# A change to a kernel

A Trainium2 kernel in raw Bass. Each change is traced through the code before it is run; then its result is given, and at the end why.

## The inputs

From the reference program:

~~~python
kernel_name = 'mk_recurrent_d1_jaxref_r4_1ce301'
~~~

The reference program's inputs, by name, type and shape:

~~~text
L0_attn_x: float32 [2, 2048, 256]
L0_attn_W_qkv: float32 [768, 256]
L0_attn_W_proj: float32 [256, 256]
L0_attn_b_proj: float32 [256]
L0_attn_ln_gamma: float32 [256]
L0_attn_ln_beta: float32 [256]
L0_attn_spatial_centers: float32 [256, 2]
L0_ffn_wqkv: float32 [2, 256, 1536]
L0_ffn_q_scale: float32 [2, 64]
L0_ffn_k_scale: float32 [2, 64]
L0_ffn_wo: float32 [2, 512, 256]
L0_ffn_ln_g: float32 [2, 256]
L0_ffn_ln_b: float32 [2, 256]
L0_ffn_w1: float32 [2, 256, 1364]
L0_ffn_b1: float32 [2, 1364]
L0_ffn_w2: float32 [2, 682, 256]
L0_ffn_b2: float32 [2, 256]
~~~

## The kernel

This version passes the check below. Parts that the changes do not touch are left out, as marked.

~~~python
from contextlib import ExitStack
import numpy as np
import concourse.bass as bass
from concourse import mybir
P = 128
F32 = mybir.dt.float32
BF16 = mybir.dt.bfloat16
ALU = mybir.AluOpType
ACT = mybir.ActivationFunctionType
AX = mybir.AxisListType
RMAX = bass.bass_isa.ReduceOp.max
BANK = 512
B, N, D = 2, 2048, 256
T = B * N
HEADS, HD = 16, 16
# ... lines 16 to 18 left out
CHUNK = 512
NCHUNK = T // CHUNK
JT = CHUNK // P
NMB = 2 * D // P
QC = N // CHUNK
KB = N // P
STEPS = B * QC * KB
GROUPS = B * QC
# ... lines 27 to 31 left out
LEAD = KB + 5
MSTEP = 13
PRING = 16
SRING = 3
ST_USES = STEPS + GROUPS
PAIRS = STEPS // 2
PV_USES = KB // 4 * 2
PVH = GROUPS * PV_USES
VW = 32
LAYERS = 2
WINDOW = 128
NWIN = N // WINDOW
LH, LD = 8, 64
INNER = LH * LD
PAIR = P // LD
NPAIR = LH // PAIR
# ... lines 48 to 53 left out
ITEMS = LAYERS * B
# ... lines 55 to 58 left out
HALF = CHUNK // 2
SUMS_STEP = 6
FIRST_STEP = 9
def build(nc, x, wqkT, wvT, wpT, b_proj, gamma, beta, centers, centersT, wqkv, qk_gain, qk_gain_swapped, rotary,
          wo, ln_gain, ln_bias, w1, b1, w2, b2, out):
    xT_dram = nc.dram_tensor("xT_scratch", (2, P, T), F32, kind="Internal").ap()
    q_dram = nc.dram_tensor("q_parts", (HEADS, PARTS * HD, T), BF16, kind="Internal").ap()
    k_dram = nc.dram_tensor("k_parts", (HEADS, PARTS * HD, T), BF16, kind="Internal").ap()
    res_dram = nc.dram_tensor("res_scratch", (T, D), F32, kind="Internal").ap()
    acc_dram = nc.dram_tensor("acc_scratch", (B, HEADS, P, N), F32, kind="Internal").ap()
    with ExitStack() as top:
        def sem(name):
            return top.enter_context(nc.semaphore(name))
# ... lines 72 to 76 left out
        wqkv_sb = keep("wqkv_sb", [P, LAYERS, 2, 3 * INNER], F32)
        w1_sb = keep("w1_sb", [P, LAYERS, 2, 2 * HB * HP], F32)
        w2_sb = keep("w2_sb", [HP, LAYERS, HB, D], F32)
        wp_sb = keep("wp_sb", [P, 2, D], F32)
        b1_sb = keep("b1_sb", [HP, LAYERS, 2 * HB], F32)
        b2_sb = keep("b2_sb", [P, LAYERS, 2], F32)
        lng_sb = keep("lng_sb", [P, LAYERS, 2], F32)
        lnb_sb = keep("lnb_sb", [P, LAYERS, 2], F32)
        gains = keep("gains", [P, LAYERS, 4, LD], F32)
# ... lines 86 to 104 left out
        xnT = phase1.enter_context(nc.sbuf_tensor("xnT", [P, 2, 2, CHUNK], F32))
# ... lines 106 to 110 left out
        rest = phase1.enter_context(nc.sbuf_tensor("rest", [P, NMB, CHUNK], F32))
        parts = phase1.enter_context(nc.sbuf_tensor("parts", [P, NMB, PARTS, CHUNK], BF16))
        phase1.close()
        q_aug = sb("q_aug", [P, B, N], BF16)
        k_aug = sb("k_aug", [P, B, N], BF16)
        v_cur = sb("v_cur", [P, B, KB, VW], F32)
        probs = sb("probs", [P, PRING, CHUNK], F32)
        acc_sb = sb("acc_sb", [P, CHUNK], F32)
        pair_max = sb("pair_max", [P, QC, 2], F32)
        row_max = sb("row_max", [P, QC], F32)
        shift = sb("shift", [P, QC, SHIFT_ROWS], BF16)
# ... lines 122 to 125 left out
        tables = fb("tables", [P, 4, LD])
        tab = fb("tab", [P, LAYERS, 4, LD])
# ... lines 128 to 131 left out
        xT = fb("xT", [P, LAYERS, B, 2, 1 + WINDOW])
        x1T = fb("x1T", [P, LAYERS, B, 2, 1 + WINDOW])
        kT = fb("kT", [P, LAYERS, B, NPAIR, 2 * WINDOW])
        vw = fb("vw", [P, LAYERS, B, 2, INNER])
# ... lines 136 to 161 left out
        wo_sb = fb("wo_sb", [P, LAYERS, NPAIR, D])
# ... lines 163 to 193 left out
        aug_loaded = [sem(f"aug_loaded{b}") for b in range(B)]
        v_copied = sem("v_copied")
        st_ready = sem("st_ready")
        smax_ready = sem("smax_ready")
        smax_read = sem("smax_read")
        max_step = sem("max_step")
        shift_ready = sem("shift_ready")
        shift_saved = sem("shift_saved")
        prob_ready = sem("prob_ready")
        bias_done = sem("bias_done")
        pv_done = sem("pv_done")
        acc_saved = sem("acc_saved")
        acc_stored = sem("acc_stored")
        phase1_end = sem("phase1_end")
# ... lines 208 to 213 stand in the diff
        final_in = [sem(f"final_in{b}") for b in range(B)]
        qk_ready = sem("qk_ready")
        v_ready = sem("v_ready")
        squares_done = sem("squares_done")
        norm_sums = sem("norm_sums")
        inv_norms = sem("inv_norms")
        q_crossed = sem("q_crossed")
        k_crossed = sem("k_crossed")
        k_added = sem("k_added")
        q_turned = sem("q_turned")
        k_turned = sem("k_turned")
        qT_done = sem("qT_done")
# ... lines 226 to 276 left out
        def parts_of(k):
            return (k // B) % LAYERS, k % B
# ... lines 279 to 286 left out
            return range(first, first + LH // 2)
        def is_final(k):
            return k % ITEMS >= ITEMS - B
        def final_of(i, k):
            return i * B + k % B
        def items(engine):
            yield 0, 0, True
            with engine.Fori(0, NWIN - 1) as i:
                for k in range(1, ITEMS + 1):
                    yield i, k, True
            for k in range(1, ITEMS):
                yield NWIN - 1, k, k < ITEMS - 1
# ... lines 299 to 310 stand in the diff
            sp.dma_start(wv_sb[:], wvT.rearrange("(k p) e -> p k e", p=P)).then_inc(consts_in, 16)
            sp.dma_start(gamma_sb[:], gamma.partition_broadcast(P)).then_inc(consts_in, 16)
            sp.dma_start(beta_sb[:], beta.partition_broadcast(P)).then_inc(consts_in, 16)
            sp.dma_start(bproj_sb[:], b_proj.partition_broadcast(P)).then_inc(consts_in, 16)
            sp.dma_start(crow[:], centersT.partition_broadcast(P)).then_inc(dist_in, 16)
            sp.dma_start(ccol[1:P, 0, :], centers[0:P - 1, :]).then_inc(dist_in, 16)
            sp.dma_start(ccol[0:1, 0, :], centers[0:1, :]).then_inc(dist_in, 16)
            sp.dma_start(ccol[:, 1, :], centers[P - 1:2 * P - 1, :]).then_inc(dist_in, 16)
            sp.dma_start(ccol[:, 2, :], centers[PTS - 1, :].partition_broadcast(P)).then_inc(dist_in, 16)
            xv = x.rearrange("b (c j p) d -> (b c) p j d", p=P, j=JT)
            def load(c, half):
                sp.dma_start(x_in[:, half], xv[c]).then_inc(x_loaded[half], 16)
            load(0, 0)
            load(1, 1)
            for u in range(2):
                nc.sync.sem_inc(xT_stored[u], 16)
            for mb in range(NMB):
                nc.sync.sem_inc(parts_stored[mb], 16 * PARTS)
            nc.sync.sem_inc(res_stored, 16)
            with nc.sync.Fori(0, NCHUNK // 2) as it:
                for u in range(2):
                    c = it * 2 + u
                    after_next = nc.sync.snap((c + 2) % NCHUNK)
                    token = nc.sync.snap(c * CHUNK)
                    sp.wait_ge(xn_ready, c + 1)
                    sp.dma_start(x_in[:, u], xv[bass.ds(after_next, 1)][0]).then_inc(x_loaded[u], 16)
                    sp.wait_ge(part3, c * NMB + 1)
                    sp.wait_ge(xnT_ready, c + 2)
                    sp.dma_start(xT_dram[:, :, bass.ds(token, CHUNK)].rearrange("k p t -> p k t"),
                                 xnT[:, u]).then_inc(xT_stored[u], 16)
                    for mb in range(NMB):
# ... lines 342 to 344 left out
                        dst = (q_dram if mb < 2 else k_dram)[heads:heads + P // HD, :, bass.ds(token, CHUNK)]
# ... lines 346 to 349 left out
                    sp.dma_start(res_dram[bass.ds(token, CHUNK), :].rearrange("(j p) d -> p j d", p=P),
# ... lines 351 to 358 left out
            nc.sync.sem_inc(phase1_end, 1)
            sp.wait_ge(phase1_end, 5)
            def load_aug(h, b):
                for dram, aug, first, single in ((q_dram, q_aug, 0, 0), (k_dram, k_aug, 1, 2)):
                    src = dram[bass.ds(h, 1), :, b * N:(b + 1) * N][0]
                    for row, part, n in ((0, first, 2), (2, single, 1), (3, 0, 3)):
                        sp.dma_start(aug[row * HD:(row + n) * HD, b, :],
                                     src[part * HD:(part + n) * HD]).then_inc(aug_loaded[b], 16)
            load_aug(0, 0)
            sp.dma_start(wqkv_sb[:], wqkv.rearrange("l (k p) e -> p l k e", p=P)).then_inc(ff_weights, 16)
            sp.dma_start(w1_sb[:], w1.rearrange("l (k p) e -> p l k e", p=P)).then_inc(ff_weights, 16)
            sp.dma_start(w2_sb[:], w2.rearrange("l (j p) e -> p l j e", p=HP)).then_inc(ff_weights, 16)
            sp.dma_start(wp_sb[:], wpT.rearrange("(k p) e -> p k e", p=P)).then_inc(ff_weights, 16)
            sp.dma_start(b1_sb[:], b1).then_inc(ff_weights, 16)
            sp.dma_start(b2_sb[:], b2).then_inc(ff_weights, 16)
            sp.dma_start(lng_sb[:], ln_gain).then_inc(ff_weights, 16)
            sp.dma_start(lnb_sb[:], ln_bias).then_inc(ff_weights, 16)
            for k, src in ((0, qk_gain), (1, qk_gain_swapped)):
                for l in range(LAYERS):
                    sp.dma_start(gains[:, l, k::2, :], src[l].partition_broadcast(P)).then_inc(ff_weights, 16)
# ... lines 379 to 407 stand in the diff
                    src = src.rearrange("h (g s d) t -> h g s d t", g=4, s=2)
                    for s_ in range(2):
                        for g in range(4):
                            sp.dma_start(heads_win[:, b, s_, f, g, :], src[:, g, s_]).then_inc(heads_in[b], 16)
            def load_finals(i):
                for b in range(B):
                    sp.wait_ge(result_stored[b], i * 16 + 16)
                    sp.dma_start(x_win[:, b], x[b, bass.ds(i * WINDOW, WINDOW), :]).then_inc(final_in[b], 16)
                    sp.dma_start(res_win[:, b], res_dram[bass.ds(i * WINDOW + b * N, WINDOW), :]).then_inc(final_in[b], 16)
            def store(i, b):
# ... lines 418 to 426 stand in the diff
                after = nc.sync.snap(i + 1)
                later = nc.sync.snap((i + 2) % NWIN)
                load_finals(i)
                for b in range(B):
                    sp.wait_ge(x_carried, at(i, b) + ITEMS)
                    load_window(after, b)
                for b in range(B):
                    sp.wait_ge(heads_ready, i * B + (b + 1))
                    load_heads(after, b)
                    if b == B - 1:
                        sp.wait_ge(tab_ready, i * LAYERS + 2 * LAYERS)
                        sp.dma_start(tables[:], rotary[bass.ds(later, 1)][0]).then_inc(tables_in, 16)
# ... lines 439 to 442 left out
            for b in range(B):
                sp.wait_ge(result_stored[b], 16 * (NWIN + 1))
                sp.wait_ge(final_in[b], 32 * NWIN)
                sp.wait_ge(x_window[b], 16 * NWIN)
                sp.wait_ge(heads_in[b], 16 * 16 * NWIN)
            sp.wait_ge(tables_in, 16 * (NWIN + 1))
        @block.gpsimd
        def _(pool):
# ... lines 451 to 458 left out
            with nc.gpsimd.Fori(0, NCHUNK) as c:
# ... lines 460 to 465 left out
                nc.gpsimd.tensor_tensor(xn2[:], xn2[:], gamma_sb[:].unsqueeze(1).to_broadcast([P, JT, D]),
                                        ALU.mult).then_inc(res_step, 1)
# ... lines 468 to 470 left out
            nc.gpsimd.sem_inc(phase1_end, 1)
# ... lines 472 to 475 left out
            pool.wait_ge(v_copied, 2)
            pool.wait_ge(v_saved, NCHUNK + 1)
            pool.wait_ge(bias_ready, 1)
            with nc.gpsimd.Fori(0, HEADS) as h:
                pool.wait_ge(pv_done, h * PVH + 1)
                for b in range(B):
                    nc.gpsimd.tensor_copy(v_cur[:, b, :, 0:HD],
                                          v_all[:, b * KB:(b + 1) * KB, bass.ds(h * HD, HD)]).then_inc(v_copied, 1)
                    for kb in range(3):
                        step = b * QC * KB + kb
                        pool.wait_ge(prob_ready, h * STEPS + (step + 2))
                        rows = P if kb < 2 else 1
# ... lines 488 to 497 stand in the diff
            nc.gpsimd.memset(half_power[:], -0.5).then_inc(ff_const, 1)
            nc.gpsimd.memset(one[:], 1.0).then_inc(ff_const, 1)
# ... lines 500 to 523 stand in the diff
                pool.wait_ge(norm_sums, at(i, k, 4 - n, 4))
                nc.gpsimd.tensor_tensor(norm, norm, half_power[:], ALU.pow).then_inc(inv_norms, 1)
            def carry_keys(i, k):
                l, b = parts_of(k)
                pool.wait_ge(scores_done, at(i, k, 2, 2))
                move(kT[:, l, b, :, 0:WINDOW], kT[:, l, b, :, WINDOW:]).then_inc(k_carried, 1)
            def widen_sums(i, k):
                b = k % B
                pool.wait_ge(inv_rows, at(i, k))
                nc.gpsimd.tensor_tensor(oT[:, b].rearrange("p j (r d) -> p (j r) d", d=LD),
                                        row_sums[:, b].unsqueeze(2).to_broadcast([P, LH, LD]),
                                        one[:].unsqueeze(1).to_broadcast([P, LH, LD]), ALU.mult).then_inc(widened, 1)
            def invert_deviation(i, k):
# ... lines 537 to 540 left out
            def carry_inputs(i, k):
                l, b = parts_of(k)
                pool.wait_ge(x1_ready, at(i, k))
                move(xT[:, l, b, :, 0:1], xT[:, l, b, :, WINDOW:]).then_inc(x_carried, 1)
            def carry_values(i, k):
                l, b = parts_of(k)
                pool.wait_ge(o_done, at(i, k))
                move(vw[:, l, b, 0], vw[:, l, b, 1]).then_inc(v_carried, 1)
# ... lines 549 to 552 left out
            def next_table(i, k):
                pool.wait_ge(k_crossed, at(i, k + 1))
                pool.wait_ge(tables_in, i * 16 + (16 * (k // ITEMS) + 32))
                rotary_table(k // B % LAYERS)
# ... lines 557 to 563 left out
                pool.wait_ge(heads_step, f + 1)
                nc.gpsimd.tensor_tensor(parts4[:, :, 0], parts4[:, :, 0], parts4[:, :, 1], ALU.add
                                        ).then_inc(heads_added, 1)
            def gate_branch(i, k):
                b, f = k % B, final_of(i, k)
                pool.wait_ge(tanh_done, f + 1)
                nc.gpsimd.tensor_tensor(silu[:, b], silu[:, b], one[:].to_broadcast([P, D]), ALU.add
                                        ).then_inc(result_step, 1)
                pool.wait_ge(y_kept, f + (1 + B))
                pool.wait_ge(result_step, f * 3 + 1)
                nc.gpsimd.tensor_tensor(silu[:, b], silu[:, b], y_tok[:, b], ALU.mult).then_inc(result_step, 1)
                pool.wait_ge(sum_ready, f + (1 + B))
                pool.wait_ge(result_step, f * 3 + 2)
# ... lines 577 to 585 stand in the diff
            for i, k, more in items(nc.gpsimd):
                widen_sums(i, k)
                if more:
                    invert_norms(i, k + 1, 1)
                invert_deviation(i, k)
                carry_inputs(i, k)
                if more:
                    invert_norms(i, k + 1, 0)
                if not is_final(k):
                    add_heads(i, k)
                carry_hidden(i, k)
                carry_values(i, k)
                if k > 0 and is_final(k - 1):
# ... lines 599 to 608 left out
        def _(act):
            act.wait_ge(dist_step, 5)
            nc.scalar.activation(dist[:], dist[:], ACT.Sqrt).then_inc(dist_sqrt, 1)
            nc.scalar.sem_inc(xnT_ready, 1)
            nc.scalar.sem_inc(v_saved, 1)
# ... lines 614 to 621 left out
            with nc.scalar.Fori(0, NCHUNK // 2) as it:
                for u in range(2):
# ... lines 624 to 637 left out
                    nc.scalar.copy(v_all[:, bass.ds(it * (2 * JT) + u * JT, JT), :],
                                   banks[:, 6:8, :].rearrange("p a (j d) -> p (a j) d", d=D)).then_inc(v_saved, 1)
            act.wait_ge(v_saved, NCHUNK + 1)
            nc.scalar.sem_inc(phase1_end, 1)
            act.wait_ge(phase1_end, 5)
            act.wait_ge(dist_scale, 1)
            nc.scalar.activation(bias_exp[:], dist[:], ACT.Exp, scale=dmax[:, 4:5]).then_inc(dist_exp, 1)
            def save_shift(group, use):
                b, qc = (group // QC) % B, group % QC
                nc.scalar.copy(q_aug[TERM_ROWS:AUG, b, qc * CHUNK:(qc + 1) * CHUNK],
                               banks[TERM_ROWS:AUG, use % SRING, 0:CHUNK // 2].bitcast(BF16)).then_inc(shift_saved, 1)
            def save_sums(h, group):
                act.wait_ge(pv_done, h * PVH + ((group + 1) * PV_USES + 1))
                act.wait_ge(acc_stored, (h * GROUPS + group) * 16 + 16)
                nc.scalar.copy(acc_sb[:], banks[:, 3, :]).then_inc(acc_saved, 1)
            nc.scalar.sem_inc(prob_ready, 1)
# ... lines 654 to 678 stand in the diff
                b = k % B
                act.wait_ge(qk_ready, at(i, k, n + 1, 2))
                nc.scalar.activation(squares[:, b, n], banks[:, lanes(b) + n, :], ACT.Square).then_inc(squares_done, 1)
            def keep_v(i, k):
                l, b = parts_of(k)
                act.wait_ge(v_ready, at(i, k))
                act.wait_ge(v_carried, at(i, k))
                nc.scalar.copy(vw[:, l, b, 1], banks[:, lanes(b) + 2, :]).then_inc(v_kept, 1)
            def keep_q(i, k):
                b = k % B
                act.wait_ge(qT_done, at(i, k))
                nc.scalar.copy(qT[:, b], banks[:, lanes(b) + 3, :]).then_inc(qT_kept, 1)
            def keep_k(i, k):
# ... lines 692 to 694 left out
                nc.scalar.copy(kT[:, l, b, :, WINDOW:],
# ... lines 696 to 765 left out
        def _(dve):
            dve.wait_ge(dist_in, 16 * 5)
            for kb in range(3):
                nc.vector.tensor_scalar(dist[:, kb, :], crow[:, 0, :], ccol[:, kb, 0:1], None, ALU.subtract)
                last = nc.vector.tensor_scalar(dtmp[:, kb, :], crow[:, 1, :], ccol[:, kb, 1:2], None, ALU.subtract)
            last.then_inc(dist_step, 1)
            dve.wait_ge(dist_step, 1)
            nc.vector.tensor_tensor(dist[:], dist[:], dist[:], ALU.mult).then_inc(dist_step, 1)
            nc.vector.tensor_tensor(dtmp[:], dtmp[:], dtmp[:], ALU.mult).then_inc(dist_step, 1)
# ... lines 775 to 780 left out
            nc.vector.tensor_scalar(dmax[:, 3:4], dmax[:, 1:2], DIST_MIN, -BIAS_STRENGTH, ALU.is_gt,
                                    ALU.mult).then_inc(dist_step, 1)
# ... lines 783 to 785 left out
            nc.vector.tensor_tensor(dmax[:, 4:5], dmax[:, 5:6], dmax[:, 3:4], ALU.mult).then_inc(dist_scale, 1)
            def layer_norm(c, n, src, dst, done):
# ... lines 788 to 795 left out
                nc.vector.tensor_tensor(between[:], between[:], between[:], ALU.mult)
                nc.vector.tensor_scalar(mv[:, n, :, 0], total[:, :, 0], 0.5, None, ALU.mult).then_inc(ln_dve[n], 1)
                dve.wait_ge(ln_dve[n], c * 5 + (3))
                nc.vector.scalar_tensor_tensor(between[:], between[:], D / 4.0, total[:, :, 1], ALU.mult,
                                               ALU.add).then_inc(ln_dve[n], 1)
                dve.wait_ge(ln_dve[n], c * 5 + (4))
                nc.vector.tensor_scalar(mv[:, n, :, 1], between[:], 1.0 / D, LN_EPS, ALU.mult, ALU.add
# ... lines 803 to 806 left out
                for j in range(JT):
                    last = nc.vector.tensor_scalar(dst[:, j, :], src[:, j, :], mv[:, n, j, 0:1], rstd[:, n, j:j + 1],
                                                   ALU.subtract, ALU.mult)
                last.then_inc(done, 1)
            nc.vector.sem_inc(rest_ready, NMB)
# ... lines 812 to 815 left out
            with nc.vector.Fori(0, NCHUNK // 2) as it:
# ... lines 817 to 830 left out
            nc.vector.sem_inc(phase1_end, 1)
# ... lines 832 to 837 left out
            def max_pair(before, t):
                q, half = (t // 2) % QC, t % 2
                dve.wait_ge(smax_ready, before + (t + 1))
                nc.vector.tensor_reduce(pair_max[:, q, half:half + 1], banks[:, 4 + 2 * (t % 2):6 + 2 * (t % 2), :],
                                        AX.XY, ALU.max).then_inc(smax_read, 1)
            def split_max(before, group):
                dve.wait_ge(smax_read, before * (PAIRS // GROUPS) + (group + 1) * (PAIRS // GROUPS) + 2)
                if group > 0:
                    dve.wait_ge(shift_saved, before + group)
                nc.vector.tensor_tensor(row_max[:], pair_max[:, :, 0], pair_max[:, :, 1], ALU.max).then_inc(max_step, 1)
                dve.wait_ge(max_step, before * 2 + (2 * group + 1))
                nc.vector.tensor_copy(shift[:, :, 0], row_max[:]).then_inc(max_step, 1)
                dve.wait_ge(max_step, before * 2 + (2 * group + 2))
                nc.vector.tensor_tensor(shift[:, :, 1], row_max[:], shift[:, :, 0], ALU.subtract).then_inc(shift_ready, 1)
            nc.vector.sem_inc(smax_read, 2)
            for t in range(PAIRS // GROUPS):
                max_pair(0, t)
# ... lines 855 to 872 stand in the diff
            H2 = LD // 2
            def cross(i, k, n, crossed_done):
                l, b = parts_of(k)
                if n == 0:
                    dve.wait_ge(tab_ready, i * LAYERS + (LAYERS * (k // ITEMS) + l + 1))
                dve.wait_ge(qk_ready, at(i, k, n + 1, 2))
                qk = banks[:, lanes(b) + n, :].rearrange("p (h d) -> p h d", d=LD)
                cos, sin = tab[:, l, 2 * n, :], tab[:, l, 2 * n + 1, :]
                cr = crossed[:, b, n].rearrange("p (h d) -> p h d", d=LD)
                nc.vector.tensor_tensor(turned[:, b, n].rearrange("p (h d) -> p h d", d=LD), qk,
                                        cos.unsqueeze(1).to_broadcast([P, LH, LD]), ALU.mult)
                for half in range(2):
                    o = slice(half * H2, (half + 1) * H2)
                    s_ = slice((1 - half) * H2, (2 - half) * H2)
                    last = nc.vector.tensor_tensor(cr[:, :, o], qk[:, :, s_],
                                                   sin[:, o].unsqueeze(1).to_broadcast([P, LH, H2]), ALU.mult)
# ... lines 889 to 893 left out
            def turn_k(i, k):
# ... lines 895 to 900 left out
                nc.vector.tensor_tensor(t8, t8, norms[:, b, LH:].unsqueeze(2).to_broadcast([P, LH, LD]),
                                        ALU.mult).then_inc(k_turned, 1)
# ... lines 903 to 908 left out
            def bound_norms(i, k, n):
# ... lines 910 to 912 left out
                nc.vector.tensor_scalar(norm, norm, NORM_MIN * NORM_MIN, 1.0 if n else QK_SCALE ** -2, ALU.max,
                                        ALU.mult).then_inc(norm_sums, 1)
            def largest(i, k, n):
# ... lines 916 to 920 left out
                nc.vector.sem_inc(scores_seen, 1)
# ... lines 922 to 931 left out
            def scale_o(i, k):
# ... lines 933 to 935 left out
                nc.vector.tensor_tensor(oT[:, b], banks[:, lanes(b), :].rearrange("p (j t) -> p j t", t=WINDOW),
                                        oT[:, b], ALU.mult).then_inc(o_kept, 1)
            def add_attention(i, k):
# ... lines 939 to 941 left out
                nc.vector.tensor_tensor(x1T[:, l, b, :, 1:], banks[:, lanes(b) + 1, 0:D]
                                        .rearrange("p (f t) -> p f t", t=WINDOW), xT[:, l, b, :, 1:],
                                        ALU.add).then_inc(x1_ready, 1)
            def normalise(i, k):
# ... lines 946 to 950 left out
                nc.vector.sem_inc(stats_seen, 1)
# ... lines 952 to 955 left out
                nc.vector.tensor_scalar(hn[:, b], h_tok, fmv[:, b, 0:1], fmv[:, b, 1:2],
                                        ALU.subtract, ALU.mult).then_inc(hn_ready, 1)
            def gate(i, k, part):
# ... lines 959 to 961 left out
                for j in range(4 * part, min(4 * part + 4, HB)):
                    last = nc.vector.scalar_tensor_tensor(
                        uT[:, b, j], banks[0:HP, lanes(b) + 2 + j // 4, (j % 4) * P:(j % 4 + 1) * P],
                        b1_sb[:, l, j:j + 1], gated[:, b, j], ALU.add, ALU.mult)
                last.then_inc(u_ready, 1)
            def add_hidden(i, k):
                l, b = parts_of(k)
                dve.wait_ge(w2_done, at(i, k))
                if l < LAYERS - 1:
                    dve.wait_ge(x_carried, at(i, k + B))
                    dst = xT[:, l + 1, b, :, 1:]
# ... lines 973 to 984 left out
            def scale_heads(i, k):
# ... lines 986 to 988 left out
                nc.vector.tensor_tensor(heads_T[:, b], heads_win[:, b, 0, :, 0, :], heads_win[:, b, 1, :, 0, :],
                                        ALU.mult).then_inc(heads_ready, 1)
# ... lines 991 to 1035 left out
        def _(pe):
            pe.wait_ge(pool_const, 2)
            pe.wait_ge(consts_in, 16 * NCONST)
            nc.tensor.sem_inc(xT_done, 1)
            nc.tensor.sem_inc(v_done, 1)
# ... lines 1041 to 1048 left out
            with nc.tensor.Fori(0, NCHUNK // 2) as it:
# ... lines 1050 to 1068 left out
            nc.tensor.sem_inc(phase1_end, 1)
            pe.wait_ge(phase1_end, 5)
            pe.wait_ge(dve_const, 1)
            def max_tile(before, t):
                pair, b, q, kq = t // 2, (t // (QC * KB)) % B, (t // (N // BANK)) % KB, t % (N // BANK)
                if t % 2 == 0:
                    pe.wait_ge(smax_read, before + (pair + 1))
                for m in range(0, P, CT):
                    last = nc.tensor.matmul(banks[m:m + CT, 4 + t % 4, :],
                                            q_aug[0:TERM_ROWS, b, q * P + m:q * P + m + CT],
                                            k_aug[0:TERM_ROWS, b, kq * BANK:(kq + 1) * BANK], start=True, stop=True)
                if t % 2 == 1:
                    last.then_inc(smax_ready, 1)
            def bank_free(h, first_step, use):
                first_use = use_of(first_step)
                if use < first_use + SRING:
                    pe.wait_ge(prob_ready, h * STEPS + (first_step + 1))
                    return
                group, kb = divmod(use - SRING, KB + 1)
                if kb == MSTEP + 1:
                    pe.wait_ge(shift_saved, h * GROUPS + (group + 2))
                else:
                    pe.wait_ge(prob_ready, h * STEPS + (group * KB + kb - (kb > MSTEP) + 2))
            def shift_rows(h, first_step, group, use):
                pe.wait_ge(shift_ready, h * GROUPS + (group + 1))
                bank_free(h, first_step, use)
                for j in range(JT):
                    last = nc.tensor.transpose(
                        banks[TERM_ROWS:AUG, (use - use_of(first_step)) % SRING, j * P // 2:(j + 1) * P // 2].bitcast(BF16),
                        shift[:, j, :], identb[:])
                last.then_inc(st_ready, 1)
            def scores_to_exp(h, first_step, step):
                group, kb, use = step // KB, step % KB, use_of(step)
                b, qc = (group // QC) % B, group % QC
                if kb == 0:
                    pe.wait_ge(shift_saved, h * GROUPS + (group + 1))
                    if group == QC:
                        pe.wait_ge(dve_const, 2)
                bank_free(h, first_step, use)
                for m in range(0, P, CT):
                    last = nc.tensor.matmul(banks[m:m + CT, (use - use_of(first_step)) % SRING, :],
                                            k_aug[0:AUG, b, kb * P + m:kb * P + m + CT],
                                            q_aug[0:AUG, b, qc * CHUNK:(qc + 1) * CHUNK], start=True, stop=True)
                last.then_inc(st_ready, 1)
            def weighted(h, group, first, half):
                b = group // QC
                if first == 0 and half == 0:
                    pe.wait_ge(acc_saved, h * GROUPS + (group + 1))
                    pe.wait_ge(v_copied, h * 2 + (3 + b))
                if half == 0:
                    if group % QC == 0 and first == 0:
                        pe.wait_ge(bias_done, h * 6 + (b * 3 + 3))
                    pe.wait_ge(prob_ready, h * STEPS + (group * KB + first + 5))
                cols = slice(half * HALF, (half + 1) * HALF)
                for g in range(4):
                    last = nc.tensor.matmul(banks[CT * g:CT * g + VW, 3, cols], v_cur[:, b, first + g, :],
                                            probs[:, (group * KB + first + g) % PRING, cols],
                                            start=(first == 0 and half == 0), stop=(first == KB - 4),
                                            skip_group_check=True)
                last.then_inc(pv_done, 1)
            nc.tensor.sem_inc(pv_done, 1)
            pe.wait_ge(aug_loaded[0], 16 * 6)
            for t in range(KB):
                max_tile(0, t)
# ... lines 1133 to 1162 stand in the diff
                if n == 0:
                    if l == 0:
                        pe.wait_ge(x_window[b], i * 16 + (16 * (k // ITEMS) + 16))
                    pe.wait_ge(x2_ready, at(i, k))
                for f in range(2):
                    last = nc.tensor.matmul(banks[:, lanes(b) + n, :], xT[:, l, b, f, 1 - f:1 - f + WINDOW],
                                            wqkv_sb[:, l, f, n * INNER:(n + 1) * INNER],
                                            start=(f == 0), stop=(f == 1))
                last.then_inc(qk_ready, 1)
            def project_v(i, k):
                l, b = parts_of(k)
                if l == 0:
                    pe.wait_ge(y_kept, final_of(i, k) + (B * (k // ITEMS) + 1))
                for f in range(2):
                    last = nc.tensor.matmul(banks[:, lanes(b) + 2, :], xT[:, l, b, f, 1 - f:1 - f + WINDOW],
# ... lines 1178 to 1181 left out
                pe.wait_ge(q_turned, at(i, k))
                if l == 0:
                    pe.wait_ge(sum_ready, final_of(i, k) + (B * (k // ITEMS) + 1))
                for j in range(NPAIR):
                    last = nc.tensor.transpose(banks[:, lanes(b) + 3, j * P:(j + 1) * P],
                                               turned[:, b, 0, j * P:(j + 1) * P], ident[:])
                last.then_inc(qT_done, 1)
            def transpose_k(i, k):
                b = k % B
                pe.wait_ge(k_turned, at(i, k))
                for j in range(NPAIR):
                    last = nc.tensor.transpose(banks[:, lanes(b), j * P:(j + 1) * P],
                                               turned[:, b, 1, j * P:(j + 1) * P], ident[:])
# ... lines 1195 to 1200 stand in the diff
                    pe.wait_ge(qT_kept, at(i, k))
                for j in range(NPAIR // 2):
                    for r in range(PAIR):
                        p = places(n)[j + r * (NPAIR // 2)]
                        rows = slice(r * LD, (r + 1) * LD)
                        col = (p % 2) * 2 * WINDOW
                        last = nc.tensor.matmul(banks[:, lanes(b) + p // 2, col:col + 2 * WINDOW],
                                                qT[rows, b, head_at(p) // 2, :], kT[rows, l, b, head_at(p) // 2, :],
                                                start=True, stop=True)
                last.then_inc(scores_done, 1)
            def transpose_probs(i, k, n):
                b = k % B
                pe.wait_ge(exp_done, at(i, k, n + 1, 2))
                for p in places(n):
                    for c in range(2):
                        col = ((p % 2) * 2 + c) * P
                        last = nc.tensor.transpose(banks[:, lanes(b) + p // 2, col:col + P],
                                                   masked[:, b, p, c * P:(c + 1) * P], ident[:])
                last.then_inc(pT_done, 1)
            def spread_sums(i, k):
                b = k % B
                pe.wait_ge(widened, at(i, k))
                pe.wait_ge(pT_kept, at(i, k, 2, 2))
                for j in range(NPAIR):
                    last = nc.tensor.transpose(banks[:, lanes(b) + 2, j * P:(j + 1) * P],
                                               oT[:, b, j, :], ident[:])
# ... lines 1227 to 1232 stand in the diff
                            hh = j * PAIR + r
                            last = nc.tensor.matmul(banks[r * LD:(r + 1) * LD, lanes(b), j * P:(j + 1) * P],
                                                    vw[:, l, b, c, hh * LD:(hh + 1) * LD], pT[:, b, place(hh), c, :],
                                                    start=(c == 0), stop=(c == 1))
# ... lines 1237 to 1242 stand in the diff
                        last = nc.tensor.matmul(banks[:, lanes(b) + 1, f * P:(f + 1) * P],
                                                wo_sb[:, l, j, f * P:(f + 1) * P], oT[:, b, j, :],
                                                start=(j == 0), stop=(j == NPAIR - 1))
                last.then_inc(wo_done, 1)
            def transpose_h(i, k):
                l, b = parts_of(k)
                pe.wait_ge(x1_ready, at(i, k))
                for f in range(2):
                    last = nc.tensor.transpose(banks[:, lanes(b) + 3, f * P:(f + 1) * P],
                                               x1T[:, l, b, f, 1 - f:1 - f + WINDOW], ident[:])
                last.then_inc(h_done, 1)
            def transpose_normed(i, k):
# ... lines 1255 to 1295 left out
            nc.tensor.sem_inc(proj_done, B)
# ... lines 1297 to 1330 left out
_INS = {
# ... lines 1332 to 1343 left out
    "rotary": lambda i: rotary_tables(),
    "wo": lambda i: i["L0_ffn_wo"],
# ... lines 1346 to 1352 left out
def rotary_tables():
    half = np.arange(0, LD, 2, dtype=np.float32)
    inv_freq = (np.float32(1.0) / np.float32(10000.0) ** (half / np.float32(LD))).astype(np.float32)
    t = np.arange(N, dtype=np.float32)
    freqs = np.concatenate([t[:, None] * inv_freq] * 2, axis=-1)
    base = (half + np.float32(0.4 * LD)) / np.float32(1.4 * LD)
    power = (t - np.float32(N // 2)) / np.float32(WINDOW // 2)
# ... lines 1360 to 1364 left out
    return np.ascontiguousarray(tabs.reshape(NWIN, WINDOW, 4, LD), dtype=np.float32)
# ... lines 1366 to 1374 left out
def kernel(**inputs):
# ... lines 1376 to 1385 left out
    out = nc.dram_tensor("out_0", (B, N, D), F32, kind="ExternalOutput").ap()
# ... lines 1387 to 1389 left out
~~~

## The check

Each version is built for the chip and then run in the instruction-level simulator with its race detector on. The run must end, and the outputs must be finite and agree with the reference within bounds. A version can fail by a data race, a semaphore race, a deadlock, NaN or inf, wrong values, a read of memory that it has not written, or a refusal by the build. The simulator fills memory that was never written with NaN and refuses most reads of bytes that still belong to an earlier tile.

## Change 1, to the kernel above

~~~diff
--- before.py
+++ after.py
@@ -208,6 +208,9 @@
         phase2_end = sem("phase2_end")
         ff_weights = sem("ff_weights")
         ff_const = sem("ff_const")
+        k_zeroed = sem("k_zeroed")
+        v_zeroed = sem("v_zeroed")
+        wo_in = sem("wo_in")
         tab_ready = sem("tab_ready")
         tables_in = sem("tables_in")
         x_window = [sem(f"x_window{b}") for b in range(B)]
@@ -299,12 +302,13 @@
         def use_of(step):
             return step + (step + KB - MSTEP - 1) // KB
         def turns(engine):
-            yield 0, range(FIRST_STEP)
-            with engine.Fori(0, HEADS) as h:
-                yield h, range(FIRST_STEP, FIRST_STEP + STEPS)
+            yield 0, range(FIRST_STEP), False
+            with engine.Fori(0, HEADS - 1) as h:
+                yield h, range(FIRST_STEP, FIRST_STEP + STEPS), False
+            yield HEADS - 1, range(FIRST_STEP, STEPS + SUMS_STEP + 1), True
         block = top.enter_context(nc.Block())
         NCONST = 5
-        FF_WEIGHTS = 16 * 13
+        FF_WEIGHTS = 16 * 12
         @block.sync
         def _(sp):
             sp.dma_start(wqk_sb[:], wqkT.rearrange("(k p) e -> p k e", p=P)).then_inc(consts_in, 16)
@@ -379,29 +383,37 @@
             nc.sync.sem_inc(acc_stored, 16)
             sp.wait_ge(st_ready, 1)
             load_aug(0, 1)
-            with nc.sync.Fori(0, HEADS) as h:
-                next_head = nc.sync.snap((h + 1) % HEADS)
+            def store_sums(h, group):
+                b, qc = group // QC, group % QC
+                sp.wait_ge(acc_saved, h * GROUPS + (group + 2))
+                sp.dma_start(acc_dram[b, bass.ds(h, 1), :, qc * CHUNK:(qc + 1) * CHUNK][0], acc_sb[:]
+                             ).then_inc(acc_stored, 16)
+            def load_window(w, b):
+                sp.dma_start(xT[:, 0, b, :, 1:], xT_dram[:, :, bass.ds(w * WINDOW + b * N, WINDOW)]
+                             .rearrange("k p t -> p k t")).then_inc(x_window[b], 16)
+            with nc.sync.Fori(0, HEADS - 1) as h:
+                next_head = nc.sync.snap(h + 1)
                 for group in range(GROUPS):
-                    b, qc = group // QC, group % QC
                     if group == QC - 1:
                         sp.wait_ge(st_ready, h * ST_USES + (STEPS // 2 + GROUPS // 2 + 1))
                         load_aug(next_head, 0)
                     if group == GROUPS - 1:
                         sp.wait_ge(st_ready, h * ST_USES + (ST_USES + 1))
                         load_aug(next_head, 1)
-                    sp.wait_ge(acc_saved, h * GROUPS + (group + 2))
-                    sp.dma_start(acc_dram[b, bass.ds(h, 1), :, qc * CHUNK:(qc + 1) * CHUNK][0], acc_sb[:]
-                                 ).then_inc(acc_stored, 16)
+                    store_sums(h, group)
+            for group in range(GROUPS):
+                store_sums(HEADS - 1, group)
+                if group == QC - 1:
+                    for b in range(B):
+                        load_window(0, b)
+                    sp.dma_start(tables[:], rotary[0]).then_inc(tables_in, 16)
             for b in range(B):
-                sp.wait_ge(aug_loaded[b], 16 * 6 * (HEADS + 1))
+                sp.wait_ge(aug_loaded[b], 16 * 6 * HEADS)
             sp.wait_ge(acc_stored, 16 * HEADS * GROUPS + 16)
             sp.wait_ge(phase2_end, 4)
-            sp.dma_start(wo_sb[:], wo.rearrange("l (k p) e -> p l k e", p=P)).then_inc(ff_weights, 16)
+            sp.dma_start(wo_sb[:], wo.rearrange("l (k p) e -> p l k e", p=P)).then_inc(wo_in, 16)
             for b in range(B):
                 nc.sync.sem_inc(result_stored[b], 16)
-            def load_window(w, b):
-                sp.dma_start(xT[:, 0, b, :, 1:], xT_dram[:, :, bass.ds(w * WINDOW + b * N, WINDOW)]
-                             .rearrange("k p t -> p k t")).then_inc(x_window[b], 16)
             def load_heads(w, b):
                 for f in range(2):
                     src = acc_dram[b, f * 8:(f + 1) * 8, :, bass.ds(w * WINDOW, WINDOW)]
@@ -418,9 +430,7 @@
                 sp.wait_ge(result_ready, i * B + (b + 1))
                 sp.dma_start(out[b, bass.ds(i * WINDOW, WINDOW), :], s_win[:, b]).then_inc(result_stored[b], 16)
             for b in range(B):
-                load_window(0, b)
                 load_heads(0, b)
-            sp.dma_start(tables[:], rotary[0]).then_inc(tables_in, 16)
             sp.wait_ge(tab_ready, LAYERS)
             sp.dma_start(tables[:], rotary[1]).then_inc(tables_in, 16)
             with nc.sync.Fori(0, NWIN - 1) as i:
@@ -488,10 +498,6 @@
                         tile = probs[0:rows, step % PRING, 1:PTS + 1]
                         nc.gpsimd.tensor_tensor(tile, tile, bias_exp[0:rows, kb, :], ALU.mult).then_inc(bias_done, 1)
             pool.wait_ge(bias_done, HEADS * 6)
-            nc.gpsimd.sem_inc(phase2_end, 1)
-            pool.wait_ge(phase2_end, 4)
-            nc.gpsimd.memset(kT[:], 0.0).then_inc(ff_const, 1)
-            nc.gpsimd.memset(vw[:], 0.0).then_inc(ff_const, 1)
             nc.gpsimd.memset(xT[:, 1], 0.0).then_inc(ff_const, 1)
             nc.gpsimd.memset(xT[:, 0, :, :, 0:1], 0.0).then_inc(ff_const, 1)
             nc.gpsimd.memset(x1T[:], 0.0).then_inc(ff_const, 1)
@@ -500,24 +506,31 @@
             nc.gpsimd.memset(mask_prev[:], 0.0).then_inc(ff_const, 1)
             nc.gpsimd.memset(mask[:, 0:WINDOW], MASKED).then_inc(ff_const, 1)
             nc.gpsimd.memset(mask[:, WINDOW:], 0.0).then_inc(ff_const, 1)
-            pool.wait_ge(ff_const, 10)
+            pool.wait_ge(ff_const, 8)
             nc.gpsimd.affine_select(out=mask_prev[:], in_=mask_prev[:], compare_op=ALU.is_ge, fill=MASKED, base=0,
                                     pattern=[[1, WINDOW]], channel_multiplier=-1).then_inc(ff_const, 1)
             nc.gpsimd.affine_select(out=mask[:, WINDOW:], in_=mask[:, WINDOW:], compare_op=ALU.is_ge, fill=MASKED,
                                     base=0, pattern=[[-1, WINDOW]], channel_multiplier=1).then_inc(ff_const, 1)
-            pool.wait_ge(ff_const, 12)
+            pool.wait_ge(ff_const, 10)
+            def rotary_table(l):
+                nc.gpsimd.tensor_tensor(tab[:, l], tables[:], gains[:, l], ALU.mult).then_inc(tab_ready, 1)
+            pool.wait_ge(ff_weights, FF_WEIGHTS)
+            pool.wait_ge(tables_in, 16)
+            for l in range(LAYERS):
+                rotary_table(l)
             for carried in (k_carried, v_carried, x_carried, x1_carried):
                 nc.gpsimd.sem_inc(carried, ITEMS)
             nc.gpsimd.sem_inc(mask_set, 1)
-            pool.wait_ge(ff_weights, FF_WEIGHTS)
+            nc.gpsimd.sem_inc(phase2_end, 1)
+            pool.wait_ge(phase2_end, 4)
+            nc.gpsimd.memset(kT[:, :, :, :, 0:WINDOW], 0.0).then_inc(k_zeroed, 1)
+            nc.gpsimd.memset(vw[:, :, :, 0], 0.0).then_inc(v_zeroed, 1)
             def move(dst, src):
                 shape = src.shape
                 ones = one[:]
                 while len(ones.shape) < len(shape):
                     ones = ones.unsqueeze(1)
                 return nc.gpsimd.tensor_tensor(dst, src, ones.to_broadcast(shape), ALU.mult)
-            def rotary_table(l):
-                nc.gpsimd.tensor_tensor(tab[:, l], tables[:], gains[:, l], ALU.mult).then_inc(tab_ready, 1)
             def invert_norms(i, k, n):
                 b = k % B
                 norm = norms[:, b, n * LH:(n + 1) * LH]
@@ -577,9 +590,6 @@
                 nc.gpsimd.tensor_tensor(s_win[:, b], s_win[:, b], silu[:, b], ALU.mult).then_inc(result_step, 1)
                 pool.wait_ge(result_step, f * 3 + 3)
                 nc.gpsimd.tensor_tensor(s_win[:, b], s_win[:, b], x_win[:, b], ALU.add).then_inc(result_ready, 1)
-            pool.wait_ge(tables_in, 16)
-            for l in range(LAYERS):
-                rotary_table(l)
             invert_norms(0, 0, 1)
             invert_norms(0, 0, 0)
             carry_keys(0, 0)
@@ -654,25 +664,27 @@
             nc.scalar.sem_inc(acc_saved, 1)
             act.wait_ge(st_ready, 1)
             save_shift(0, 0)
-            for h, steps in turns(nc.scalar):
+            for h, steps, ends in turns(nc.scalar):
                 first_use = use_of(steps[0])
                 for step in steps:
                     group, kb, use = step // KB, step % KB, use_of(step)
+                    if kb == SUMS_STEP and group > 0:
+                        save_sums(h, group - 1)
+                    if ends and step >= STEPS:
+                        continue
                     act.wait_ge(st_ready, h * ST_USES + (use + 2))
                     act.wait_ge(pv_done, h * PVH + (1 if step < PRING else (step - PRING) // 4 * 2 + 3))
                     nc.scalar.activation(probs[:, step % PRING, :], banks[:, (use - first_use) % SRING, :], ACT.Exp,
                                          scale=SCALE).then_inc(prob_ready, 1)
-                    if kb == MSTEP:
+                    if kb == MSTEP and not (ends and group + 1 == GROUPS):
                         act.wait_ge(st_ready, h * ST_USES + (use + 3))
                         save_shift(group + 1, use + 1 - first_use)
-                    if kb == SUMS_STEP and group > 0:
-                        save_sums(h, group - 1)
             act.wait_ge(acc_saved, HEADS * GROUPS + 1)
-            act.wait_ge(prob_ready, HEADS * STEPS + (FIRST_STEP + 1))
-            act.wait_ge(shift_saved, HEADS * GROUPS + 1)
+            act.wait_ge(prob_ready, HEADS * STEPS + 1)
+            act.wait_ge(shift_saved, HEADS * GROUPS)
             nc.scalar.sem_inc(phase2_end, 1)
             act.wait_ge(phase2_end, 4)
-            act.wait_ge(ff_const, 12)
+            act.wait_ge(ff_const, 10)
             act.wait_ge(ff_weights, FF_WEIGHTS)
             nc.scalar.sem_inc(y_kept, B)
             def square(i, k, n):
@@ -855,18 +867,19 @@
             split_max(0, 0)
             for t in range(PAIRS // GROUPS, (LEAD + 1) // 2 - 1):
                 max_pair(0, t)
-            for h, steps in turns(nc.vector):
+            for h, steps, ends in turns(nc.vector):
                 for step in steps:
-                    group, kb = step // KB, step % KB
                     tile = step + LEAD
+                    if ends and tile >= STEPS:
+                        continue
                     if tile % 2 == 1:
                         max_pair(h * PAIRS, tile // 2)
                     if tile % KB == KB - 1:
                         split_max(h * GROUPS, tile // KB)
-            dve.wait_ge(smax_read, HEADS * PAIRS + ((FIRST_STEP + LEAD) // 2 + 2))
+            dve.wait_ge(smax_read, HEADS * PAIRS + 2)
             nc.vector.sem_inc(phase2_end, 1)
             dve.wait_ge(phase2_end, 4)
-            dve.wait_ge(ff_const, 12)
+            dve.wait_ge(ff_const, 10)
             dve.wait_ge(ff_weights, FF_WEIGHTS)
             nc.vector.sem_inc(sum_ready, B)
             nc.vector.sem_inc(x2_ready, B)
@@ -1133,30 +1146,32 @@
             shift_rows(0, 0, 0, 0)
             for t in range(KB, LEAD):
                 max_tile(0, t)
-            for h, steps in turns(nc.tensor):
+            for h, steps, ends in turns(nc.tensor):
                 first_step = steps[0]
                 for step in steps:
                     group, kb = step // KB, step % KB
-                    if step > first_step:
+                    if step > first_step and not (ends and step >= STEPS):
                         scores_to_exp(h, first_step, step)
                     tile = step + LEAD
                     if tile == STEPS // 2:
                         pe.wait_ge(aug_loaded[1], h * 96 + 96)
-                    if tile == STEPS:
+                    if tile == STEPS and not ends:
                         pe.wait_ge(aug_loaded[0], h * 96 + 192)
-                    max_tile(h * PAIRS, tile)
+                    if not (ends and tile >= STEPS):
+                        max_tile(h * PAIRS, tile)
                     ago, first, half = PV_PLAN.get(kb, (-2 * GROUPS, 0, 0))
-                    if group + ago >= 0:
+                    if group + ago >= 0 and not (ends and group + ago >= GROUPS):
                         weighted(h, group + ago, first, half)
                     if step == first_step:
                         scores_to_exp(h, first_step, step)
-                    if kb == MSTEP:
+                    if kb == MSTEP and not (ends and group + 1 >= GROUPS):
                         shift_rows(h, first_step, group + 1, use_of(step) + 1)
             pe.wait_ge(pv_done, HEADS * PVH + 1)
-            pe.wait_ge(prob_ready, HEADS * STEPS + (FIRST_STEP + 1))
             nc.tensor.sem_inc(phase2_end, 1)
-            pe.wait_ge(phase2_end, 4)
-            pe.wait_ge(ff_const, 12)
+            pe.wait_ge(prob_ready, HEADS * STEPS + 1)
+            pe.wait_ge(acc_saved, HEADS * GROUPS + 1)
+            pe.wait_ge(smax_read, HEADS * PAIRS + 2)
+            pe.wait_ge(ff_const, 10)
             pe.wait_ge(ff_weights, FF_WEIGHTS)
             def project(i, k, n):
                 l, b = parts_of(k)
@@ -1195,6 +1210,8 @@
                 last.then_inc(kT_done, 1)
             def scores(i, k, n):
                 l, b = parts_of(k)
+                if k == 0 and n == 0:
+                    pe.wait_ge(k_zeroed, 1)
                 if n == 0:
                     pe.wait_ge(v_kept, at(i, k))
                     pe.wait_ge(kT_kept, at(i, k))
@@ -1227,6 +1244,8 @@
                 last.then_inc(spread_done, 1)
             def weighted_values(i, k):
                 l, b = parts_of(k)
+                if k == 0:
+                    pe.wait_ge(v_zeroed, 1)
                 for j in range(NPAIR):
                     for c in range(2):
                         for r in range(PAIR):
@@ -1237,6 +1256,8 @@
                 last.then_inc(o_done, 1)
             def project_o(i, k):
                 l, b = parts_of(k)
+                if k == 0:
+                    pe.wait_ge(wo_in, 16)
                 pe.wait_ge(o_kept, at(i, k))
                 for f in range(2):
                     for j in range(NPAIR):
~~~

### Trace

1. Hunks in order.
- New semaphores `k_zeroed`, `v_zeroed`, `wo_in`.
- `turns` yields a flag; heads 0..14 loop, and head 15 is a tail over `range(FIRST_STEP, STEPS + SUMS_STEP + 1)`. `FF_WEIGHTS` becomes 16*12.
- SP: `store_sums` and `load_window` move up; `xT` windows and `tables` load during head 15; aug totals drop by one head; `wo_sb` signals `wo_in`.
- Pool: memsets of `xT`, `x1T` and masks, plus `rotary_table`, move before `phase2_end`; `kT` and `vw` are zeroed in one half only, after it.
- ACT: `save_sums` moves before the exp, with tail guards and new totals.
- DVE: tail guard and new total.
- PE: tail guards; waits on `prob_ready`, `acc_saved` and `smax_read` replace `phase2_end`.
- PE: new waits in `scores`, `weighted_values` and `project_o`.

2. Trip counts. STEPS = 2*4*16 = 128, GROUPS = 8, PAIRS = 64, PVH = 64, LEAD = 21. The prologue is steps 0..8, the loop is 9..136 for heads 0..14, and the tail is 9..134 for head 15. `prob_ready`: 1 + 9 + 15*128 + 119 = 2049 = HEADS*STEPS + 1, as ACT and PE wait.

3. `shift_saved`: 1 from `save_shift(0, 0)`, 8 per looped head gives 120, and the tail gives 7 because kb 13 of group 7 is skipped. The sum is 128 = HEADS*GROUPS. PE skips `shift_rows` at the same place, and DVE's last `split_max` is tile 127, group 7, so nothing produces a shift without a consumer. The last scores wait, 15*8 + 8 = 128, is met.

4. `smax_read`: 2 initial, 10 pairs before the turns, pair 10 at step 0 (tile 21), and so on; tile 127 gives pair 63. The total is 2 + 16*64 = HEADS*PAIRS + 2. PE guards `max_tile` by the same `tile >= STEPS`, so reader and writer stop together.

5. `acc_saved`: 1 + 8 per head = 129. In the tail, step 134 is group 8, kb 6, where ACT runs `save_sums(15, 7)` and then continues past the exp. It waits for `pv_done` 15*64 + 65 = 1025. `PV_PLAN` is left out; its late entries for the previous group must fall at kb 0..6 for the tail to emit them. The printed `STEPS + SUMS_STEP + 1` covers exactly kb 6.

6. Can moving `save_sums` before the exp of kb 6 close a cycle? ACT stops at step 22, say, until group 0's pv is done. PE at step 22 first runs scores, where `bank_free` needs a prob three uses back, step 19, which ACT has issued. PE can therefore run through steps 22, 23 and 24 without exp 22. `weighted` for group 0 needs probabilities 0..15 only. PE blocks at step 25 at the earliest, so no cycle arises for entries up to kb 8.

7. SP. For each batch, `load_aug` runs once outside the loop and 15 times within it: 16 loads of 6 DMAs, so `16 * 6 * HEADS` holds. PE's wait for batch 1 in head 15 is 15*96 + 96 = 1536, equal to the total. Its batch 0 wait for a following head is guarded. In loop head 14, `st_ready` h*136 + 137 is reached by uses PE issues in that iteration, so SP does not stall.

8. Weights: wqkv, w1, w2, wp, b1, b2, lng and lnb are 8, and gains add 4; 12*16 = 192. `wo_sb` is read by PE only in `project_o`, which waits `wo_in` 16 at k == 0; `items` yields k = 0 only as the first item and the loop starts at 1. Later items follow on PE.

9. `ff_const`: `xT[:, 1]`, the `xT` first column, `x1T`, `half_power`, `one`, `mask_prev` and two halves of `mask` are 8; two selects make 10. All waits agree. The `xT` memset covers column 0 and the DMA covers columns `1:`, so these bytes are disjoint.

10. `kT` and `vw` halves. The memsets cover `0:WINDOW` and slot 0. The other halves are written by `keep_k` and `keep_v` before PE's waits on `kT_kept` and `v_kept`. PE waits `k_zeroed` before the first scores and `v_zeroed` before the first weighted values. Pool's `carry_keys` waits `scores_done` and `carry_values` waits `o_done`, so both follow the memsets through PE. The earlier `sem_inc(carried, ITEMS)` lets ACT write only the halves the memsets do not touch.

11. PE no longer waits `phase2_end`. Does it overwrite banks still being read? Banks 0 to 2 are covered by `prob_ready` and the shift waits, bank 3 by `acc_saved`, and banks 4 to 7 by `smax_read`. The Trainium skill says an overlapping access of two engines in one bank and quadrant is a collision; these waits separate them. The first `project` also waits `x2_ready`, which DVE raises after `phase2_end`.

12. Does `phase2_end` = 4 still mean all readers are done? PE raises it after `pv_done` 1025, which follows every score through exp; ACT checks its probs, sums and shifts, DVE checks the max tiles, and Pool checks `bias_done`. For the readers on these four engines it does.

13. Tables. `tables_in` 16 comes from `rotary[0]` alone, because the second load waits `tab_ready` LAYERS. The Pool wait before its `phase2_end` increment depends on SP's group 3 store, which does not depend on Pool's increment. No cycle.

14. Memory reuse. Do `tables`, `tab`, `mask`, `xT` and `x1T` lie over bytes phase 2 still uses? They are now written during head 15, by SP after group 3's store and by Pool after its last `bias_done`. The lines defining `fb` and its base are left out. These five kinds are the first allocated, about 1 + 2 + 1.5 + 4 + 4 KiB; `kT`, `vw` and `wo_sb` follow, and these stay behind `phase2_end`. That split fits a base over bytes dead since phase 1, with later tensors over live buffers. The printed lines show no overlap, though this cannot be settled.

15. Weighing: all counts, halves and bank handovers close. The riskiest new access is the SP and Pool writes of `xT` and `tables` during head 15, whose addresses are unprinted; the closest evidence is the retained wait for `kT`, `vw` and `wo_sb`. The forecast is a pass, with a data race through overlaid bytes as the main alternative.

Verdict before the run: it passes the check (chance of passing: 72 in 100).

### Result

The version deadlocked.

~~~text
DeadlockException: Deadlock detected!
simulate(): machine quiescent with 49 timeline(s) still parked — deadlock:
  core 0 I-2502: parked on SemWait { wait: SyncWait { sync_type: semaphore, id: 141, ant_name: Some("st_ready"), wait_mode: sem_ge_imm, wait_value: Some(2177), wait_reg: None }, receive_overhead_ns: 4 }
  core 0 I-3727: parked on SemWait { wait: SyncWait { sync_type: semaphore, id: 153, ant_name: Some("phase2_end"), wait_mode: sem_ge_imm, wait_value: Some(4), wait_reg: None }, receive_overhead_ns: 11 }
  core 0 I-396: parked on SemWait { wait: SyncWait { sync_type: semaphore, id: 150, ant_name: Some("acc_saved"), wait_mode: sem_ge_imm, wait_value: Some(129), wait_reg: None }, receive_overhead_ns: 0 }
  core 0 I-8102: parked on SemWait { wait: SyncWait { sync_type: semaphore, id: 147, ant_name: Some("prob_ready"), wait_mode: sem_ge_imm, wait_value: Some(2049), wait_reg: None }, receive_overhead_ns: 29 }
[cut]
~~~

## Trying a fix

The cut message shows `st_ready` awaited at 2177 = 15*136 + 137. That is ACT's `use + 2` for step 127, whose `use_of` is 135. Change 1 made PE skip `shift_rows` at kb 13 of group 7 in the tail, but `use_of` still numbers that shift as use 133. PE therefore raises only 1 + 15*136 + 128 + 7 = 2176. Exp 127 never runs, `prob_ready` stays below PE's 2049, the last sums leave `acc_saved` below SP's 129, and `phase2_end` never reaches 4. Step 126 also waits one too high, 2176 for 2175. A repair can count one less after the skipped shift, in ACT's wait. A bare PE `sem_inc` instead could overtake step 125's matmul increment. SP's `st_ready` waits end with head 14 and stay right.

~~~diff
--- before.py
+++ after.py
@@ -673,5 +673,5 @@
                     if ends and step >= STEPS:
                         continue
-                    act.wait_ge(st_ready, h * ST_USES + (use + 2))
+                    act.wait_ge(st_ready, h * ST_USES + (use + 2 - int(ends and step > STEPS - KB + MSTEP)))
                     act.wait_ge(pv_done, h * PVH + (1 if step < PRING else (step - PRING) // 4 * 2 + 3))
                     nc.scalar.activation(probs[:, step % PRING, :], banks[:, (use - first_use) % SRING, :], ACT.Exp,
~~~

Steps 126 and 127 now wait for 2175 and 2176, exactly the counts of their own scores, so the last probabilities, sums and `phase2_end` follow. Bank numbering is unchanged, and `bank_free` for uses 134 and 135 asks for steps 124 and 125, which are done. The main risk is what the deadlock hid: early writes of `xT`, `tables` and the masks at unprinted addresses, and left-out waits in phase 3. These weigh moderately against a pass. Chance of passing: 83 in 100.

The patched version passed the check.

The pass confirms that the lowered waits of steps 126 and 127 were all that held the version up in the simulator; the patched version was not run on a chip. The patch cures the fault: each of the two exps waits for its own scores and no more. It adds no order and gives up no part of the change. The early writes of `xT`, `tables` and the masks stand, and the check found no race in them.

## Why change 1 failed

The rule comes from the code's arithmetic: a wait above the sum of all increments never ends. The Trainium skill's page "Debugging Trainium Hangs" names unsatisfiable semaphore waits as a cause, so a chip would hang too. Before the change, every loop iteration ran `shift_rows` at kb 13 of group 7 for the next head, the last iteration included, so each use that `use_of` reserves was announced.

The trace in hindsight. Step 3 saw the skip: "PE skips `shift_rows` at the same place". It balanced `shift_saved` and `shift_ready` but did not recount the semaphore that `shift_rows` itself raises in `last.then_inc(st_ready, 1)`. The printed `use_of`, `ST_USES` and ACT's `use + 2` were enough to find the shortfall.

Step 2's total for `prob_ready` counted the instructions in ACT's list, not those that can run; 2048 increments complete. Step 15's "all counts, halves and bank handovers close" was therefore false, and steps 5, 11 and 12 rest in part on waits that are never met in the failing version.

The overlay doubt in step 14 is not a fault that the check finds: the patched version keeps those early writes and passes.

To carry over. When a peeled last iteration drops an instruction, recount every semaphore that instruction increments against all later absolute waits on it, in the tail and after it, especially where the wait value comes from an index such as `use_of` that still reserves the dropped slot.
